# A change to a kernel

A Trainium2 kernel in raw Bass. Each change is traced through the code before it is run; then its result is given, and at the end why.

## The inputs

The reference program's inputs, by name, type and shape:

~~~text
L0_attn_x: float32 [16, 256, 128]
L0_attn_gamma_in: float32 [128]
L0_attn_Wq: float32 [128, 1024]
L0_attn_Wk: float32 [128, 1024]
L0_attn_Wv: float32 [128, 1024]
L0_attn_gnn_w: float32 [2, 64, 64]
L0_attn_gnn_b: float32 [2, 64]
L0_attn_lin_w: float32 [64, 64]
L0_attn_lin_b: float32 [64]
L0_attn_Wo: float32 [1024, 128]
L0_attn_gamma_out: float32 [128]
L0_ffn_norm_weight: float32 [128]
L0_ffn_router_weight: float32 [8, 128]
L0_ffn_gate_up_weight: float32 [8, 704, 128]
L0_ffn_down_weight: float32 [8, 128, 352]
L0_ffn_residual_alpha: float32 []
~~~

## The kernel

This version passes the check below. Parts that the changes do not touch are left out, as marked.

~~~python
from contextlib import ExitStack
import concourse.bass as bass
from concourse import mybir
P = 128
BATCHES, TOKENS, DIM = 16, 256, 128
HEADS, DHEAD = 16, 64
PAIRS = HEADS // 2
TILES = TOKENS // P
HD = HEADS * DHEAD
ALL = BATCHES * TOKENS
EXPERTS, HID = 8, 352
CHOICES = 2
SIDE = TILES * CHOICES
EARLY = BATCHES - 2
ROOM = BATCHES * TILES
FIRST = EARLY * SIDE - EXPERTS
STEPS = BATCHES * SIDE + EXPERTS - 1
DONE = EARLY * SIDE + EXPERTS - 1
BINS = 2 * EXPERTS
RING = 8
CHUNK = 4
CHUNKS_OUT = BATCHES * TILES // CHUNK
CHUNKS_DONE = EARLY * TILES // CHUNK
ROWS = ALL * CHOICES
ROW = DIM + 2
ID, SHARE = DIM, DIM + 1
CLEAR = 8
SLOT_ROWS = (EXPERTS * ROOM + EXPERTS) * P
CHUNKS = [(c, min(P, HID - c)) for c in range(0, HID, P)]
NC = len(CHUNKS)
EPS_LN, EPS_RMS = 1e-5, 1e-6
MASKED = -3.0e38
SCALE = DHEAD ** -0.5
f32, f32r, bf16, u32 = mybir.dt.float32, mybir.dt.float32r, mybir.dt.bfloat16, mybir.dt.uint32
ALU = mybir.AluOpType
ACT = mybir.ActivationFunctionType
X = mybir.AxisListType.X
assert SLOT_ROWS % (CLEAR * P) == 0 and RING % 2 == 0
class Signal:
    def __init__(self, sem, per):
        self.sem, self.per = sem, per
    def wait(self, engine, turn, k):
        engine.wait_ge(self.sem, turn * self.per + k)
def build_program(nc, x, wq, wk, wv, wvT, gnn_w, gnn_b, lin_wT, lin_b, wo, gamma_in, gamma_out,
# ... lines 45 to 47 left out
    def sb(name, shape, dt=f32, where=ctx):
        return where.enter_context(nc.sbuf_tensor(name, shape, dt))
    def sem(name):
        return ctx.enter_context(nc.semaphore(name))
    with ctx:
        bank = [ctx.enter_context(nc.psum_tensor(f"bank{i}", [P, 512], f32)) for i in range(8)]
        x_all = sb("x_all", [P, BATCHES * TILES, DIM])
        y_now = sb("y_now", [P, TILES, DIM])
        ident = sb("ident", [P, P])
        half = sb("half", [P, TILES])
        gout = sb("gout", [P, DIM])
# ... lines 59 to 71 left out
        rs4 = sb("rs4", [P, TILES])
        t4 = sb("t4", [P, TILES, DIM])
        z4 = sb("z4", [P, SIDE, ROW])
        sq4 = sb("sq4", [P, TILES, DIM])
        ss4 = sb("ss4", [P, TILES])
        lg = sb("lg", [P, TILES, EXPERTS])
# ... lines 78 to 99 left out
        upto = sb("upto", [P, EXPERTS, EXPERTS])
        used = sb("used", [P, EXPERTS])
        tiles_full = sb("tiles_full", [P, EXPERTS])
        tiles_early = sb("tiles_early", [P, EXPERTS])
        tiles_all = sb("tiles_all", [P, EXPERTS])
        done = sb("done", [P, EXPERTS])
        last_step = sb("last_step", [P, EXPERTS])
        gap_to = sb("gap_to", [P, EXPERTS])
        passed_by = sb("passed_by", [P, EXPERTS, EXPERTS])
        taken = sb("taken", [P, EXPERTS, ROOM])
        passed = sb("passed", [P, FIRST, EXPERTS])
        upto_bin = sb("upto_bin", [P, BINS, BINS])
        bin_tiles = sb("bin_tiles", [P, BINS])
        bin_start = sb("bin_start", [P, BINS + 1])
        bin_end = sb("bin_end", [P, BINS])
        bin_gap = sb("bin_gap", [P, BINS])
        bin_next = sb("bin_next", [P, BINS])
        step_f = sb("step_f", [P, 2, STEPS])
        step_expert = sb("step_expert", [P, STEPS], u32)
        step_row = sb("step_row", [P, STEPS], u32)
        zin = sb("zin", [P, RING, ROW])
        gu_lo = sb("gu_lo", [P, EXPERTS, 2 * HID], f32r)
        def at(name, shape, dt=f32):
            return sb(name, shape, dt, attn)
        raw = at("raw", [P, 3, HD])
        wvt = at("wvt", [P, PAIRS, P])
        linT = at("linT", [P, P])
        maskf = at("maskf", [P, P])
        before_f = at("before_f", [P, P])
        w_hi = at("w_hi", [P, 2, HD], f32r)
        w_lo = at("w_lo", [P, 2, HD], f32r)
        v_hi = at("v_hi", [P, HD], f32r)
        v_lo = at("v_lo", [P, HD], f32r)
        vnat = at("vnat", [P, TILES, HD])
        ea = at("ea", [P, 3, 2, P])
        eb = at("eb", [P, 3, 2, 2 * P])
        deg = at("deg", [P, 3, 4, DHEAD])
        qk = at("qk", [P, 2, 2 * TOKENS])
        gt0 = at("gt0", [P, PAIRS, 2, TOKENS])
        gt1 = at("gt1", [P, PAIRS, 2, P])
        gvT = at("gvT", [P, PAIRS, TOKENS])
        vT = at("vT", [P, PAIRS, TOKENS])
        aT = at("aT", [P, PAIRS, TOKENS])
        f1T = at("f1T", [P, 4, TOKENS])
        g1 = at("g1", [P, 2, TILES, P])
        dT = at("dT", [P, TOKENS])
        z1 = at("z1", [P, 2, TOKENS])
        z2 = at("z2", [P, 2, TOKENS])
        f2T = at("f2T", [P, 4, TOKENS])
        wo_sb = at("wo_sb", [P, PAIRS, P])
        gw = at("gw", [P, 2, P])
        gb = at("gb", [P, 2])
        cy_hi = at("cy_hi", [P, P], f32r)
        cy_lo = at("cy_lo", [P, P], f32r)
        lwo = at("lwo", [P, PAIRS, P])
        ident_bf = at("ident_bf", [P, P], bf16)
        mask = at("mask", [P, 2, P], bf16)
        idw = at("idw", [P, 2 * P])
        stat = at("stat", [P, TILES, 6])
        mv_ = at("mv_", [P, TILES, 2])
        ve = at("ve", [P, TILES])
        rstd = at("rstd", [P, TILES])
        xh = at("xh", [P, TILES, DIM])
        xn = at("xn", [P, TILES, DIM])
        xt_hi = at("xt_hi", [P, TOKENS], f32r)
        xt_lo = at("xt_lo", [P, TOKENS], f32r)
        nmax = at("nmax", [P, 3, 4])
        ssum = at("ssum", [P, 3, 4])
        den = at("den", [P, 3, 4])
        rs = at("rs", [P, 3, 4])
        wgt = at("wgt", [P, 3, 4])
        attn.close()
        raw_gu = sb("raw_gu", [P, 2, 2 * HID])
        dn = sb("dn", [P, EXPERTS, NC, DIM])
        gu_hi = sb("gu_hi", [P, EXPERTS, 2 * HID], f32r)
        ssg = sb("ssg", [P, 2, HID])
        shT = sb("shT", [P, 2, NC, P])
        zout = sb("zout", [P, RING, DIM])
        sz_hi = sb("sz_hi", [P, 2, P], f32r)
        sz_lo = sb("sz_lo", [P, 2, P], f32r)
        shid = sb("shid", [P, 2, NC * P])
        passed_by_bin = sb("passed_by_bin", [P, BINS, BINS])
        passed_bin = sb("passed_bin", [P, STEPS - FIRST, BINS])
        counted = sb("counted", [P, STEPS - FIRST, BINS])
# ... lines 184 to 187 left out
        w_dn = sem("w_dn")
        k_pads, k_half, k_ident, k_idw = sem("k_pads"), sem("k_half"), sem("k_ident"), sem("k_idw")
        k_consts, k_shape, k_dn0 = sem("k_consts"), sem("k_shape"), sem("k_dn0")
        k_high, k_low, k_vlow, k_casts = sem("k_high"), sem("k_low"), sem("k_vlow"), sem("k_casts")
# ... lines 192 to 238 left out
        def xt(t):
            return slice(t * P, (t + 1) * P)
        def tokens(b):
            return bass.ds(b * TILES, TILES)
        SMALL_ALL = 12 * 16
        FOLD_ALL = 6 * 16
        POWERS = (3, 9, 13)
        NORMED = 14
        GAP, ONE_HOT = 3, 7
        TABLE_FIRST, TABLE_REST = 16, 38
        LOGITS, PLACES = slice(0, TILES * EXPERTS), slice(0, (SIDE + 1) * EXPERTS)
        AUX_Z, AUX_LOGITS, AUX_PLACES = slice(P, 3 * P), slice(3 * P, 3 * P + TILES * EXPERTS), \
            slice(3 * P + TILES * EXPERTS, 3 * P + TILES * EXPERTS + (SIDE + 1) * EXPERTS)
        SCORE_BANKS = (1, 2, 6)
        TURNED_BANKS = (4, 5, 3, 4)
        TILE_SCORES = (slice(0, P), slice(P, 3 * P))
        VALUE_BANKS = (3, 4, 5, 3)
        L1_BANK, L2_IN_BANK, L2_BANK = 0, 2, 1
        MIX, DEG = slice(0, TOKENS), slice(TOKENS, 2 * TOKENS)
        def score_bank(n, a):
            return bank[SCORE_BANKS[(2 * n + a) % 3]]
        def live(j):
            return 0 <= j < STEPS
        def used_before(j, slot):
            return (j - slot + RING - 1) // RING
        BY_POOL = (4, 5)
        block = ctx.enter_context(nc.Block())
        @block.sync
        def _(sp):
# ... lines 268 to 276 left out
            for h in range(2):
                at_ = slice(h * DHEAD, (h + 1) * DHEAD)
                sp.dma_start(linT[at_, at_], lin_wT).then_inc(w_fold, 16)
                sp.dma_start(lb[at_, :], lin_b).then_inc(w_fold, 16)
            for h in range(2):
                at_ = slice(h * DHEAD, (h + 1) * DHEAD)
                for l in range(2):
                    sp.dma_start(gw[at_, l, at_], gnn_w[l]).then_inc(w_small, 16)
                    sp.dma_start(gb[at_, l:l + 1], gnn_b[l:l + 1, :].rearrange("o d -> d o")).then_inc(w_small, 16)
            for dst, src in ((normw[:, :], norm_w), (rtT[:, :], routerT),
                             (gout[:, :], gamma_out.to_broadcast([P, DIM])),
                             (alph[:, :], alpha.to_broadcast([P, 1]))):
                sp.dma_start(dst, src).then_inc(w_small, 16)
            sp.dma_start(x_all[:, TILES:, :], xv[:, TILES:, :]).then_inc(w_x, 16)
# ... lines 291 to 306 left out
            def fetch(k):
                t = slice(k * CHUNK, (k + 1) * CHUNK)
                sp.dma_start(got[:, t, :, :], pv[:, t, :, :]).then_inc(w_got[k], 16)
            def store(k):
                if k in BY_POOL:
                    sp.wait_ge(p_sum, BY_POOL.index(k) + 1)
                else:
                    sp.wait_ge(d_sum, sum(i not in BY_POOL for i in range(k)) + 1)
                t = slice(k * CHUNK, (k + 1) * CHUNK)
                sp.dma_start(ov[:, t, :], x_all[:, t, :]).then_inc(w_out, 16)
            def all_rows(j):
                for slot in range(RING):
                    sp.wait_ge(w_row[slot], 16 * used_before(j, slot))
            def load(j, row):
                if j >= RING:
                    sp.wait_ge(w_row[j % RING], 16 * (j // RING))
                sp.dma_start(zin[:, j % RING, :], slots[bass.ds(row, P), :]).then_inc(w_zin[j % RING], 16)
            load_reg = [sp.alloc_register(f"load_row{i}") for i in range(RING)]
            for j in range(STEPS):
                if j == 0:
                    sp.wait_ge(d_tab, TABLE_FIRST)
                if j == FIRST:
                    sp.wait_ge(d_tab, TABLE_REST)
                    z_free.wait(sp, BATCHES, 0)
                if j % RING == 0:
                    n = min(RING, STEPS - j)
                    sp.load(load_reg[:n], step_row[0:1, j:j + n])
                    rows = [sp.snap(r, min_val=0, max_val=SLOT_ROWS - P) for r in load_reg[:n]]
                load(j, rows[j % RING])
            all_rows(DONE)
            for k in range(CHUNKS_DONE):
                fetch(k)
            for k in range(2):
                store(k)
            all_rows(STEPS)
            for k in range(CHUNKS_DONE, CHUNKS_OUT):
                fetch(k)
            for k in range(2, CHUNKS_OUT):
                store(k)
            sp.wait_ge(w_out, 16 * CHUNKS_OUT)
        @block.gpsimd
        def _(pool):
            nc.gpsimd.memset(half[:, :], -0.5).then_inc(k_half, 1)
            nc.gpsimd.memset(gw[:, :, :], 0.0)
            nc.gpsimd.memset(linT[:, :], 0.0).then_inc(k_pads, 1)
            nc.gpsimd.memset(ident[:, :], 0.0)
            nc.gpsimd.memset(maskf[:, :], 0.0)
            nc.gpsimd.memset(idw[:, :], 0.0).then_inc(k_shape, 1)
            pool.wait_ge(k_shape, 1)
            nc.gpsimd.affine_select(out=ident[:, :], in_=ident[:, :], compare_op=ALU.not_equal, fill=1.0,
                                    base=0, pattern=[[-1, P]], channel_multiplier=1)
            nc.gpsimd.affine_select(out=maskf[:, :], in_=maskf[:, :], compare_op=ALU.is_ge, fill=MASKED,
                                    base=0, pattern=[[-1, P]], channel_multiplier=1).then_inc(k_ident, 1)
            def more_constants():
                nc.gpsimd.affine_select(out=idw[:, P:2 * P], in_=idw[:, P:2 * P], compare_op=ALU.not_equal, fill=1.0,
                                        base=0, pattern=[[-1, P]], channel_multiplier=1).then_inc(k_idw, 1)
            def low_values():
                pool.wait_ge(k_high, 3)
                for h in range(2):
                    cols = slice(h * 512, (h + 1) * 512)
                    nc.gpsimd.tensor_tensor(v_lo[:, cols], raw[:, 2, cols], v_hi[:, cols].bitcast(f32),
                                            ALU.subtract).then_inc(k_vlow, 1)
            def late_constants():
                nc.gpsimd.memset(zero[:, :], 0.0)
                nc.gpsimd.memset(upto_bin[:, :, :], 1.0)
                nc.gpsimd.memset(bin_next[:, :], 1.0)
                nc.gpsimd.memset(before_f[:, :], 1.0)
                nc.gpsimd.memset(upto[:, :, :], 1.0)
                nc.gpsimd.memset(ones_bf[:, :], 1.0)
                nc.gpsimd.memset(eq_bf[:, :, :], 0.0).then_inc(k_shape, 1)
                pool.wait_ge(k_shape, 2)
                nc.gpsimd.memset(bin_next[:, EXPERTS - 1:EXPERTS], 1.0 - EXPERTS)
                nc.gpsimd.memset(bin_next[:, BINS - 1:], 0.0)
                nc.gpsimd.memset(bin_start[:, BINS:], float(EXPERTS * ROOM))
                nc.gpsimd.affine_select(out=upto_bin[:, :, :], in_=upto_bin[:, :, :], compare_op=ALU.is_ge, fill=0.0,
                                        base=0, pattern=[[1, BINS], [-1, BINS]], channel_multiplier=0)
                nc.gpsimd.affine_select(out=before_f[:, :], in_=before_f[:, :], compare_op=ALU.is_gt, fill=0.0,
                                        base=0, pattern=[[1, P]], channel_multiplier=-1)
                nc.gpsimd.affine_select(out=upto[:, :, :], in_=upto[:, :, :], compare_op=ALU.is_ge, fill=0.0,
                                        base=0, pattern=[[1, EXPERTS], [-1, EXPERTS]], channel_multiplier=0)
                nc.gpsimd.iota(zero[:, :].rearrange("p (r d) -> p r d", d=ROW)[:, :, ID].bitcast(u32),
                               pattern=[[1, CLEAR]], base=ROWS, channel_multiplier=CLEAR)
                nc.gpsimd.iota(ids[:, :, :], pattern=[[P * CHOICES, BATCHES * TILES], [1, CHOICES]], base=0,
                               channel_multiplier=CHOICES)
                for o, by, base in ((iot, 1, 0), (first_row, ROOM * P, 0), (next_row, ROOM * P, 0), (tile_from, P, 0),
                                    (tile_to, P, P), (step_no, 1, 0)):
                    last = nc.gpsimd.iota(o[:, :], pattern=[[by, o.shape[1]]], base=base, channel_multiplier=0,
                                          allow_small_or_imprecise_dtypes=True)
                last.then_inc(k_consts, 1)
            def deviation(b, step, d_step):
                d_ln.wait(pool, b, d_step)
                nc.gpsimd.tensor_tensor(rstd[:, :], ve[:, :], half[:, 0:TILES], ALU.pow).then_inc(p_ln.sem, 1)
            def graph(b, n):
                s = n % 3
                d_w.wait(pool, b, n + 1)
                nc.gpsimd.tensor_tensor(ea[:, s], ea[:, s],
                                        wgt[:, s, 0:2].unsqueeze(2).to_broadcast([P, 2, P]), ALU.mult)
                nc.gpsimd.tensor_tensor(eb[:, s], eb[:, s],
                                        wgt[:, s, 2:4].unsqueeze(2).to_broadcast([P, 2, 2 * P]),
                                        ALU.mult).then_inc(p_g.sem, 1)
            def degrees(b, n):
                s = n % 3
                if n >= 3:
                    s_deg.wait(pool, b, n - 2)
                nc.gpsimd.tensor_tensor(deg[:, s], den[:, s, :].unsqueeze(2).to_broadcast([P, 4, DHEAD]),
                                        rs[:, s, :].unsqueeze(2).to_broadcast([P, 4, DHEAD]),
                                        ALU.mult).then_inc(p_deg.sem, 1)
            def token_power(p, i):
                d_st.wait(pool, p, POWERS[i])
                nc.gpsimd.tensor_tensor(rs4[:, :], ve4[:, :], half[:, :], ALU.pow).then_inc(p_st.sem, 1)
            def scatter(p, c):
                nc.gpsimd.indirect_dma_start(slots, bass.IndirectOffsetOnAxis(ap=row_now[:, c:c + 1], axis=0),
                                             z4[:, c, :], None).then_inc(z_free.sem, 16)
            def rows_out(j):
                d_zout.wait(pool, j, 1)
                nc.gpsimd.indirect_dma_start(
                    pairs, bass.IndirectOffsetOnAxis(ap=zin[:, j % RING, ID:ID + 1].bitcast(u32), axis=0),
                    zout[:, j % RING, :], None, bounds_check=ROWS - 1, oob_is_err=False).then_inc(w_row[j % RING], 16)
            def total(k, n):
                t = slice(k * CHUNK, (k + 1) * CHUNK)
                pool.wait_ge(w_got[k], 16)
                nc.gpsimd.tensor_tensor(got[:, t, 0, :], got[:, t, 0, :], got[:, t, 1, :], ALU.add).then_inc(p_part, 1)
                pool.wait_ge(p_part, n + 1)
                nc.gpsimd.tensor_tensor(x_all[:, t, :], x_all[:, t, :], got[:, t, 0, :], ALU.add).then_inc(p_sum, 1)
                pool.wait_ge(p_sum, n + 1)
            def gate_up_low(e):
                pool.wait_ge(k_gu_hi, e + 1)
                nc.gpsimd.tensor_tensor(gu_lo[:, e, :], raw_gu[:, e % 2, :], gu_hi[:, e, :].bitcast(f32),
                                        ALU.subtract).then_inc(k_gu_lo, 1)
# ... lines 436 to 521 left out
        def _(pe):
            def product(o, st, mo, first, last, **more):
                nc_mm = nc.tensor.matmul
                return nc_mm(o, st, mo, start=first, stop=last, **more)
            def product3(o, st_hi, st_lo, mo_hi, mo_lo, first=True, last=True, **more):
                product(o, st_hi, mo_lo, first, False, **more)
                product(o, st_lo, mo_hi, False, False, **more)
                return product(o, st_hi, mo_hi, False, last, **more)
            def folded_lin(part):
                if part == 0:
                    pe.wait_ge(w_fold, FOLD_ALL)
                else:
                    pe.wait_ge(k_kept, 1)
                for g in range(4 * part, 4 * part + 4):
                    mm = product(bank[7][:, (g % 4) * P:(g % 4 + 1) * P], linT[:, :], wo_sb[:, g, :], True, True)
                mm.then_inc(k_fold, 1)
            def folded_rest():
                pe.wait_ge(k_kept, 2)
                for g in range(PAIRS):
                    product(bank[7][:, 0:P], wvt[:, g, :], wo_sb[:, g, :], g == 0, g == PAIRS - 1)
                for g in range(PAIRS):
                    mm = product(bank[7][:, P:P + 1], wo_sb[:, g, :], lb[:, :], g == 0, g == PAIRS - 1)
                mm.then_inc(k_fold, 1)
            def x_transposed(b, earlier):
                d_ln.wait(pe, b, 8)
                if earlier is not None:
                    a_exp.wait(pe, earlier, 2 * PAIRS - 1)
                for t in range(TILES):
                    mm = nc.tensor.transpose(bank[6][:, xt(t)], xn[:, t, :], ident[:, :])
                mm.then_inc(s_xt.sem, 1)
            def values(b, c, earlier):
# ... lines 553 to 562 left out
                if c == 3:
                    a_v.wait(pe, b, 1)
                cols = slice(h * 512, (h + 1) * 512)
                product3(bank[VALUE_BANKS[c]][:, :], xt_hi[:, xt(t)], xt_lo[:, xt(t)],
                         v_hi[:, cols], v_lo[:, cols]).then_inc(s_v.sem, 1)
            def queries_keys(b, n, earlier=None):
                if n == 0:
                    if earlier is not None:
                        d_z1.wait(pe, earlier, PAIRS)
                    a_xt.wait(pe, b, 1)
                    d_xt.wait(pe, b, 1)
                else:
                    a_qk.wait(pe, b, n)
                cols = slice(n * P, (n + 1) * P)
                product3(bank[0][:, 0:TOKENS], w_hi[:, 0, cols], w_lo[:, 0, cols], xt_hi[:, :], xt_lo[:, :])
                product3(bank[0][:, TOKENS:], w_hi[:, 1, cols], w_lo[:, 1, cols],
                         xt_hi[:, :], xt_lo[:, :]).then_inc(s_qk.sem, 1)
            def scores(b, n, before=None, routed=None):
                a_qk.wait(pe, b, n + 1)
                if n == 0 and before is not None:
                    d_z2.wait(pe, before, PAIRS)
                    a_g1.wait(pe, before, PAIRS)
                if n == 1 and routed is not None:
                    d_ch.wait(pe, routed, 1)
                if n >= 1:
                    a_exp.wait(pe, b, 2 * n - 1)
                q, k = qk[:, n % 2, 0:TOKENS], qk[:, n % 2, TOKENS:]
                for a in range(2):
                    diagonal = score_bank(n, a)[:, :].rearrange("p (t j) -> p t j", t=2)[:, :, 0:P]
                    product(diagonal, ident_bf[:, :], mask[:, :, :], True, False, skip_group_check=True)
                for t in range(TILES):
                    for a in range(2):
                        rows = slice(a * DHEAD, (a + 1) * DHEAD)
                        mm = product(score_bank(n, a)[:, TILE_SCORES[t]], q[rows, xt(t)], k[rows, 0:(t + 1) * P],
                                     False, True, skip_group_check=True)
                mm.then_inc(s_s.sem, 1)
            def values_transposed(b, i):
                a_v.wait(pe, b, (2, 3, 4, 4)[i])
                if i == 3:
                    a_vt.wait(pe, b, 1)
                o = bank[TURNED_BANKS[i]]
                for m in range(2):
                    n = 2 * i + m
                    for t in range(TILES):
                        mm = nc.tensor.transpose(o[:, m * TOKENS + t * P:m * TOKENS + (t + 1) * P],
                                                 vnat[:, t, n * P:(n + 1) * P], ident[:, :])
                mm.then_inc(s_vt.sem, 1)
            def transposes(b, n):
                s = n % 3
                p_g.wait(pe, b, n + 1)
                if n >= 1:
                    a_gt.wait(pe, b, n)
                else:
                    a_vt.wait(pe, b, 4)
                for a in range(2):
                    nc.tensor.transpose(bank[3][:, a * TOKENS:a * TOKENS + P], ea[:, s, a, :], ident[:, :])
                    nc.tensor.transpose(bank[3][:, a * TOKENS + P:(a + 1) * TOKENS], eb[:, s, a, 0:P], ident[:, :])
                for a in range(2):
                    mm = nc.tensor.transpose(bank[4][:, a * P:(a + 1) * P], eb[:, s, a, P:], ident[:, :])
                mm.then_inc(s_t.sem, 1)
            def mixed(o, left, n):
                for tile, moving, cols in ((0, gt0, slice(0, TOKENS)), (1, gt1, slice(P, TOKENS))):
                    for a in range(2):
                        rows = slice(a * DHEAD, (a + 1) * DHEAD)
                        mm = product(o[rows, cols], left(tile, a), moving[:, n, a, :], tile == 0,
                                     tile == 1, skip_group_check=True)
                return mm
            def differences(b, n):
                a_gt.wait(pe, b, n + 1)
                if n >= 1:
                    a_d.wait(pe, b, n)
                mixed(bank[5][:, MIX], lambda t, a: vnat[:, t, n * P + a * DHEAD:n * P + (a + 1) * DHEAD], n)
            def degrees(b, n):
                p_deg.wait(pe, b, n + 1)
                for t in range(TILES):
                    mm = nc.tensor.transpose(
                        bank[5][:, DEG][:, xt(t)],
                        deg[:, n % 3, 2 * t:2 * t + 2, :].rearrange("p a c -> p (a c)"), ident[:, :])
                mm.then_inc(s_deg.sem, 1)
            def output_natural(b):
                d_yT.wait(pe, b, 1)
                for t in range(TILES):
                    mm = nc.tensor.transpose(bank[7][:, xt(t)], yT[:, xt(t)], ident[:, :])
                mm.then_inc(s_yn.sem, 1)
            def layer1(b, n):
                if isinstance(b, int) and b == 0 and n == 0:
                    pe.wait_ge(w_small, SMALL_ALL)
                a_d.wait(pe, b, n + 1)
                if n == 0:
                    a_qk.wait(pe, b, PAIRS)
                else:
                    d_z1.wait(pe, b, n)
                product(bank[L1_BANK][:, 0:TOKENS], gw[:, 0, :], gvT[:, n, :], True, True).then_inc(s_f1.sem, 1)
            def layer2_in(b, n):
                a_f1.wait(pe, b, n + 1)
                if n >= 1:
                    a_g1.wait(pe, b, n)
                for t in range(TILES):
                    mm = product(bank[L2_IN_BANK][:, xt(t)], f1T[:, n % 4, xt(t)], gw[:, 1, :], True, True)
                mm.then_inc(s_g1.sem, 1)
            def layer2(b, n):
                a_g1.wait(pe, b, n + 1)
                if n >= 1:
                    d_z2.wait(pe, b, n)
                mixed(bank[L2_BANK][:, 0:TOKENS],
                      lambda t, a: g1[:, n % 2, t, a * DHEAD:(a + 1) * DHEAD], n).then_inc(s_h2.sem, 1)
            def output_start(b, before, routed):
                if routed is not None:
                    pe.wait_ge(d_pre, routed + 1)
                if before is not None:
                    d_y.wait(pe, before, 1)
                else:
                    pe.wait_ge(k_cy, 2)
                product3(bank[7][:, 0:TOKENS], cy_hi[:, :], cy_lo[:, :], xt_hi[:, :], xt_lo[:, :], last=False)
            def output_graph(b, n):
                a_f2.wait(pe, b, n + 1)
                product(bank[7][:, 0:TOKENS], lwo[:, n, :], f2T[:, n % 4, :], False, False).then_inc(s_og.sem, 1)
            def output_attended(b, n):
                d_a.wait(pe, b, n + 1)
                mm = product(bank[7][:, 0:TOKENS], wo_sb[:, n, :], aT[:, n, :], False, n == PAIRS - 1)
                if n == PAIRS - 1:
                    mm.then_inc(s_y.sem, 1)
# ... lines 685 to 796 left out
            def tokens_transposed(p, o, free=None):
                d_st.wait(pe, p, NORMED)
                if free is not None:
                    d_xt.wait(pe, free, 1)
                for t in range(TILES):
                    mm = nc.tensor.transpose(o[:, xt(t)], z4[:, t, 0:DIM], ident[:, :])
                mm.then_inc(s_zt.sem, 1)
            def logits(p, o):
                if isinstance(p, int) and p == BATCHES - 1:
                    pe.wait_ge(d_zt, 1)
                else:
                    a_zt.wait(pe, p, 1)
                for t in range(TILES):
                    mm = product(o[:, t * EXPERTS:(t + 1) * EXPERTS], zT[:, xt(t)], rtT[:, :], True, True)
                mm.then_inc(s_lg.sem, 1)
            def places(p, o, free=None):
                d_ch.wait(pe, p, ONE_HOT)
                if free is not None:
                    d_y.wait(pe, free, 1)
                o = o.rearrange("p (c e) -> p c e", e=EXPERTS)
                product(o, before_bf[:, :], eq_bf[:, :, :], True, False, skip_group_check=True)
                for c in range(SIDE):
                    mm = product(o[:, c + 1:, :], ones_bf[:, :],
                                 eq_bf[:, c:c + 1, :].to_broadcast([P, SIDE - c, EXPERTS]), False, c == SIDE - 1,
                                 skip_group_check=True)
                mm.then_inc(s_pre.sem, 1)
            expert_reg = [pe.alloc_register(f"expert{i}") for i in range(4)]
            def load_expert(j):
                pe.load([expert_reg[j % 4]], step_expert[0:1, j:j + 1])
                return pe.snap(expert_reg[j % 4], min_val=0, max_val=EXPERTS - 1)
            def slots_transposed(j):
                pe.wait_ge(w_zin[j % RING], 16 * (j // RING + 1))
                nc.tensor.transpose(bank[4][:, 0:P], zin[:, j % RING, 0:DIM], ident[:, :]).then_inc(s_tz.sem, 1)
            def sorted_gate_up(j, e):
                d_zlo.wait(pe, j, 1)
                if j >= 2:
                    d_hid.wait(pe, j - 2, 1)
                def half_of(w, part):
                    return w[:, bass.ds(e, 1), part * HID:(part + 1) * HID].rearrange("p o h -> p (o h)")
                for part in range(2):
                    mm = product3(bank[2 * part + j % 2][:, 0:HID], sz_hi[:, j % 2, :], sz_lo[:, j % 2, :],
                                  half_of(gu_hi, part), half_of(gu_lo, part))
                    mm.then_inc(s_gu.sem, 1)
            def hidden_transposed(j):
                d_hid.wait(pe, j, 1)
                if j >= 2:
                    a_ht.wait(pe, j - 2, 1)
                for c in range(NC):
                    mm = nc.tensor.transpose(bank[5 + j % 2][:, xt(c)], shid[:, j % 2, xt(c)], ident[:, :])
                mm.then_inc(s_ht.sem, 1)
            def routed(k):
                p, last = BATCHES - 2, BATCHES - 1
                if k == 0:
                    logits(p, bank[7][:, AUX_LOGITS])
                if k == 4:
                    places(p, bank[7][:, AUX_PLACES])
                if k == 19:
                    tokens_transposed(last, bank[7][:, AUX_Z])
                if k == 21:
                    logits(last, bank[7][:, AUX_LOGITS])
                if k == 25:
                    places(last, bank[7][:, AUX_PLACES])
            def sorted_down(j, e):
                a_ht.wait(pe, j, 1)
                if j >= 1:
                    d_zout.wait(pe, j - 1, 1)
                routed(j)
                for c in range(NC):
                    mm = product(bank[7][:, 0:DIM], shT[:, j % 2, c, :],
                                 dn[:, bass.ds(e, 1), c, :].rearrange("p o d -> p (o d)"), c == 0, c == NC - 1)
                mm.then_inc(s_down.sem, 1)
            def sorted_stage():
# ... lines 869 to 879 left out
                for j in range(STEPS + 2):
# ... lines 881 to 895 left out
                    if live(j - 1):
                        hidden_transposed(j - 1)
            pe.wait_ge(k_ident, 1)
            x_transposed(0, None)
            pe.wait_ge(k_low, 2)
# ... lines 901 to 919 left out
        def _(act):
            def copy(o, i, **more):
                return nc.scalar.activation(o, i, ACT.Copy, **more)
            def high_weights():
                for n, o, scale in ((0, w_hi[:, 0, :], 1.0), (1, w_hi[:, 1, :], SCALE), (2, v_hi[:, :], 1.0)):
                    act.wait_ge(w_raw[n], 16)
                    copy(o, raw[:, n, :], scale=scale).then_inc(k_high, 1)
            def folded_lin(part):
                act.wait_ge(k_fold, part + 1)
                copy(lwo[:, 4 * part:4 * part + 4, :],
                     bank[7][:, :].rearrange("p (g n) -> p g n", g=4)).then_inc(k_kept, 1)
            def x_high(b):
                s_xt.wait(act, b, 1)
                copy(xt_hi[:, :], bank[6][:, 0:TOKENS], scale=gin[:, :]).then_inc(a_xt.sem, 1)
            def values(b, c):
                s_v.wait(act, b, c + 1)
                t, h = c % 2, c // 2
                copy(vnat[:, t, h * 512:(h + 1) * 512], bank[VALUE_BANKS[c]][:, :]).then_inc(a_v.sem, 1)
            def queries_keys(b, n):
                s_qk.wait(act, b, n + 1)
                copy(qk[:, n % 2, :], bank[0][:, :]).then_inc(a_qk.sem, 1)
            def exps(b, n, a):
                d_max.wait(act, b, 2 * n + 1 + a)
                if n >= 3 and a == 0:
                    s_t.wait(act, b, n - 2)
                s = n % 3
                for t, e in ((0, ea), (1, eb)):
                    i = 2 * t + a
                    done = nc.scalar.activation(e[:, s, a, :], score_bank(n, a)[:, TILE_SCORES[t]], ACT.Exp,
                                                bias=nmax[:, s, i:i + 1], accum_out=ssum[:, s, i:i + 1])
                done.then_inc(a_exp.sem, 1)
            def values_transposed(b, i):
                s_vt.wait(act, b, i + 1)
                copy(vT[:, 2 * i:2 * i + 2, :],
                     bank[TURNED_BANKS[i]][:, :].rearrange("p (n i) -> p n i", n=2)).then_inc(a_vt.sem, 1)
            def graph(b, n):
                s_t.wait(act, b, n + 1)
                copy(gt0[:, n, :, :], bank[3][:, :].rearrange("p (a i) -> p a i", a=2))
                copy(gt1[:, n, :, :], bank[4][:, 0:2 * P].rearrange("p (a i) -> p a i", a=2)).then_inc(a_gt.sem, 1)
            def mixed_values(b, n):
                d_a.wait(act, b, n + 1)
                copy(gvT[:, n, :], bank[5][:, MIX]).then_inc(a_d.sem, 1)
            def gelu1(b, n):
                if isinstance(b, int) and b == 0 and n == 0:
                    act.wait_ge(w_small, SMALL_ALL)
                d_z1.wait(act, b, n + 1)
                if n >= 4:
                    d_z2.wait(act, b, n - 3)
                nc.scalar.activation(f1T[:, n % 4, :], z1[:, n % 2, :], ACT.Gelu,
                                     bias=gb[:, 0:1]).then_inc(a_f1.sem, 1)
            def layer2_in(b, n):
                s_g1.wait(act, b, n + 1)
                if n >= 2:
                    s_h2.wait(act, b, n - 1)
                copy(g1[:, n % 2, :, :],
                     bank[L2_IN_BANK][:, 0:TOKENS].rearrange("p (t d) -> p t d", t=TILES)).then_inc(a_g1.sem, 1)
            def gelu2(b, n):
                d_z2.wait(act, b, n + 1)
                if n >= 4:
                    s_og.wait(act, b, n - 3)
                nc.scalar.activation(f2T[:, n % 4, :], z2[:, n % 2, :], ACT.Gelu,
                                     bias=gb[:, 1:2]).then_inc(a_f2.sem, 1)
# ... lines 982 to 1067 left out
            def tokens_transposed(p, o):
                s_zt.wait(act, p, 1)
                copy(zT[:, :], o[:, 0:TOKENS], scale=normw[:, :]).then_inc(a_zt.sem, 1)
            def shares_ratio(p):
                d_ch.wait(act, p, GAP)
                nc.scalar.activation(ratio[:, :], gap[:, :], ACT.Exp, scale=-1.0).then_inc(a_ratio.sem, 1)
            def slots_high(j):
                s_tz.wait(act, j, 1)
                if j >= 2:
                    s_gu.wait(act, 2 * (j - 2), 2)
                copy(sz_hi[:, j % 2, :], bank[4][:, 0:P], scale=normw[:, :]).then_inc(a_zh.sem, 1)
            def silu(j):
                s_gu.wait(act, 2 * j, 1)
                if j >= 2:
                    d_hid.wait(act, j - 2, 1)
                nc.scalar.activation(ssg[:, j % 2, :], bank[j % 2][:, 0:HID], ACT.Silu).then_inc(a_silu.sem, 1)
            def hidden_transposed(j):
                s_ht.wait(act, j, 1)
                if j >= 2:
                    s_down.wait(act, j - 2, 1)
                copy(shT[:, j % 2, :, :],
                     bank[5 + j % 2][:, 0:NC * P].rearrange("p (c n) -> p c n", c=NC)).then_inc(a_ht.sem, 1)
# ... lines 1090 to 1099 left out
                    if j == 3:
                        shares_ratio(BATCHES - 2)
                    if j == 24:
                        shares_ratio(BATCHES - 1)
            act.wait_ge(k_half, 1)
            copy(warm[:, :], half[:, 0:1])
            high_weights()
            act.wait_ge(w_gin, 16)
            x_high(0)
            queries_keys(0, 0)
            values(0, 0)
            queries_keys(0, 1)
            batch(0, None, None, 1)
            batch(1, 0, None, 2)
            with act.Fori(2, BATCHES - 1) as b:
                batch(b, b - 1, b - 2, b + 1)
            batch(BATCHES - 1, BATCHES - 2, BATCHES - 3, None)
            sorted_stage()
        @block.vector
        def _(dve):
            V = nc.vector
            def low_weights(n):
                dve.wait_ge(k_high, n + 1)
                V.scalar_tensor_tensor(w_lo[:, n, :], raw[:, n, :], (1.0, SCALE)[n], w_hi[:, n, :].bitcast(f32),
                                       ALU.mult, ALU.subtract).then_inc(k_low, 1)
            def mask_casts():
                dve.wait_ge(k_ident, 1)
                V.tensor_copy(ident_bf[:, :], ident[:, :])
                for a in range(2):
                    done = V.tensor_copy(mask[:, a, :], maskf[:, :])
                done.then_inc(k_casts, 1)
            def before_cast():
                dve.wait_ge(k_consts, 1)
                V.tensor_copy(before_bf[:, :], before_f[:, :]).then_inc(k_casts, 1)
            def folded_values():
                dve.wait_ge(k_fold, 3)
                V.tensor_copy(yb[:, :], bank[7][:, P:P + 1])
                V.tensor_copy(cy_hi[:, :], bank[7][:, 0:P]).then_inc(k_cy, 1)
                dve.wait_ge(k_cy, 1)
                V.tensor_tensor(cy_lo[:, :], bank[7][:, 0:P], cy_hi[:, :].bitcast(f32),
                                ALU.subtract).then_inc(k_cy, 1)
            def small_weights():
                dve.wait_ge(w_small, SMALL_ALL)
                V.tensor_scalar(alph[:, :], alph[:, :], -0.5, 2.0, ALU.max, ALU.min).then_inc(k_alph, 1)
                dve.wait_ge(k_alph, 1)
            def wait_ahead(signal, turn, k):
                signal.wait(dve, turn, k)
                V.memset(hold[:, :], 0.0)
            def stats(b, src, step):
                for t in range(TILES):
                    done = V.bn_stats(stat[:, t, :], src(t))
                done.then_inc(d_ln.sem, 1)
            def aggregate(b, step):
                wait_ahead(d_ln, b, step)
                for t in range(TILES):
                    done = V.bn_aggr(mv_[:, t, :], stat[:, t, :])
                done.then_inc(d_ln.sem, 1)
                d_ln.wait(dve, b, step + 1)
                V.tensor_scalar(ve[:, :], mv_[:, :, 1], EPS_LN, None, ALU.add).then_inc(d_ln.sem, 1)
            def normalise(b, step, power, o, src):
                p_ln.wait(dve, b, power)
                for t in range(TILES):
                    done = V.tensor_scalar(o[:, t, :], src(t), mv_[:, t, 0:1], rstd[:, t:t + 1],
                                           ALU.subtract, ALU.mult)
                done.then_inc(d_ln.sem, 1)
            def x_tile(b):
                return lambda t: x_all[:, bass.ds(b * TILES + t, 1), :].rearrange("p o d -> p (o d)")
# ... lines 1167 to 1180 left out
            def x_low(b):
                a_xt.wait(dve, b, 1)
                V.scalar_tensor_tensor(xt_lo[:, :], bank[6][:, 0:TOKENS], gin[:, :],
                                       xt_hi[:, :].bitcast(f32), ALU.mult, ALU.subtract).then_inc(d_xt.sem, 1)
            def maxima(b, n, a):
                s_s.wait(dve, b, n + 1)
                for t in range(TILES):
                    i = 2 * t + a
                    done = V.tensor_reduce(nmax[:, n % 3, i:i + 1], score_bank(n, a)[:, TILE_SCORES[t]], X, ALU.max,
                                           negate=True)
                done.then_inc(d_max.sem, 1)
            def adjacency(b, n):
# ... lines 1193 to 1197 left out
                for a in range(2):
                    V.scalar_tensor_tensor(ea[:, s, a, :], ident[:, :], ssum[:, s, a:a + 1], ea[:, s, a, :],
                                           ALU.mult, ALU.max, accum_out=den[:, s, a:a + 1])
                for a in range(2):
# ... lines 1202 to 1205 left out
            def weights(b, n):
                s = n % 3
                d_e.wait(dve, b, n + 1)
                V.reciprocal(wgt[:, s, :], den[:, s, :]).then_inc(d_w.sem, 1)
            def difference(b, n):
                s_deg.wait(dve, b, n + 1)
                V.tensor_tensor(dT[:, :], bank[5][:, MIX], vT[:, n, :], ALU.subtract).then_inc(d_d.sem, 1)
            def attended(b, n):
                d_d.wait(dve, b, n + 1)
                V.tensor_tensor(aT[:, n, :], bank[5][:, DEG], dT[:, :], ALU.mult).then_inc(d_a.sem, 1)
            def output_bias(b):
                s_y.wait(dve, b, 1)
                V.tensor_scalar(yT[:, :], bank[7][:, 0:TOKENS], yb[:, :], None, ALU.add).then_inc(d_yT.sem, 1)
            def output_kept(b):
                s_yn.wait(dve, b, 1)
                V.tensor_copy(y_now[:, :, :],
                              bank[7][:, 0:TOKENS].rearrange("p (t d) -> p t d", t=TILES)).then_inc(d_y.sem, 1)
            def layer1_out(b, n):
                s_f1.wait(dve, b, n + 1)
                if n >= 2:
                    a_f1.wait(dve, b, n - 1)
                V.tensor_tensor(z1[:, n % 2, :], bank[L1_BANK][:, 0:TOKENS], vT[:, n, :], ALU.add).then_inc(d_z1.sem, 1)
            def layer2_out(b, n):
                s_h2.wait(dve, b, n + 1)
                if n >= 2:
                    a_f2.wait(dve, b, n - 1)
                V.tensor_tensor(z2[:, n % 2, :], bank[L2_BANK][:, 0:TOKENS], f1T[:, n % 4, :],
                                ALU.add).then_inc(d_z2.sem, 1)
            def gate_up_high(e):
                dve.wait_ge(w_gu[e % 2], 16 * (e // 2 + 1))
                if e == 0:
                    s_qk.wait(dve, BATCHES - 1, PAIRS)
                V.tensor_copy(gu_hi[:, e, :], raw_gu[:, e % 2, :]).then_inc(k_gu_hi, 1)
# ... lines 1239 to 1385 left out
                def __init__(self, steps, turn, n):
                    self.steps, self.turn, self.n = steps, turn, n
                def done(self, ins):
                    self.n += 1
                    ins.then_inc(self.steps.sem, 1)
                def ready(self):
                    self.steps.wait(dve, self.turn, self.n)
                def ready_ahead(self):
                    wait_ahead(self.steps, self.turn, self.n)
# ... lines 1395 to 1397 left out
                def tile(whole, t):
                    return whole[:, bass.ds(p * TILES + t, 1), :].rearrange("p o d -> p (o d)")
                def y(t):
                    return y_now[:, t, :]
                def x(t):
                    return tile(x_all, t)
                def moments(src, s):
                    if s.n:
                        s.ready_ahead()
                    for t in range(TILES):
                        last = V.bn_stats(st4[:, t, :], src(t))
                    s.done(last)
                def variances(s):
                    s.ready_ahead()
                    for t in range(TILES):
                        last = V.bn_aggr(mv4[:, t, :], st4[:, t, :])
                    s.done(last)
                    s.ready()
                    s.done(V.tensor_scalar(ve4[:, :], mv4[:, :, 1], EPS_LN, None, ALU.add))
                def normalised(src, s, power):
                    p_st.wait(dve, p, power)
                    for t in range(TILES):
                        last = V.tensor_scalar(t4[:, t, :], src(t), mv4[:, t, 0:1], rs4[:, t:t + 1],
                                               ALU.subtract, ALU.mult)
                    s.done(last)
# ... lines 1423 to 1471 left out
            def take_logits(p, o):
                s_lg.wait(dve, p, 1)
                Steps(d_ch, p, 0).done(V.tensor_copy(lg[:, :, :], o.rearrange("p (t e) -> p t e", t=TILES)))
# ... lines 1475 to 1504 left out
                    def w(r):
                        return z4[:, r * TILES:(r + 1) * TILES, SHARE]
# ... lines 1507 to 1516 left out
            def take_places(p, o):
                s_pre.wait(dve, p, 1)
                V.tensor_copy(pre_sb[:, :, :], o.rearrange("p (c e) -> p c e", e=EXPERTS)).then_inc(d_pre, 1)
# ... lines 1520 to 1537 left out
                def __init__(self, n):
                    self.n = n
                def then(self, ins):
                    self.n += 1
                    ins.then_inc(d_tab, 1)
                def ready(self):
                    dve.wait_ge(d_tab, self.n)
                def tiles_of(self, o, edge, compare):
                    self.then(V.tensor_tensor(taken[:, :, :], used[:, :].unsqueeze(2).to_broadcast([P, EXPERTS, ROOM]),
                                              edge[:, :].unsqueeze(1).to_broadcast([P, EXPERTS, ROOM]), compare))
                    self.ready()
                    self.then(V.tensor_reduce(o[:, :], taken[:, :, :], X, ALU.add))
                    self.ready()
                def counts(self):
                    self.ready()
                    self.then(V.tensor_tensor(used[:, :], next_row[:, :], first_row[:, :], ALU.subtract))
                    self.ready()
            REST = STEPS - FIRST
# ... lines 1556 to 1661 left out
            def slots_low(j):
                a_zh.wait(dve, j, 1)
                V.scalar_tensor_tensor(sz_lo[:, j % 2, :], bank[4][:, 0:P], normw[:, :],
                                       sz_hi[:, j % 2, :].bitcast(f32), ALU.mult, ALU.subtract).then_inc(d_zlo.sem, 1)
            def sorted_hidden(j):
                s_gu.wait(dve, 2 * j, 2)
                a_silu.wait(dve, j, 1)
                if j >= 2:
                    s_ht.wait(dve, j - 2, 1)
                V.tensor_tensor(shid[:, j % 2, 0:HID], bank[2 + j % 2][:, 0:HID], ssg[:, j % 2, :],
                                ALU.mult).then_inc(d_hid.sem, 1)
            def slots_out(j):
                s_down.wait(dve, j, 1)
                if j >= RING:
                    dve.wait_ge(w_row[j % RING], 16 * (j // RING))
                V.tensor_scalar(zout[:, j % RING, :], bank[7][:, 0:DIM], zin[:, j % RING, SHARE:SHARE + 1], None,
                                ALU.mult).then_inc(d_zout.sem, 1)
            def last_transposed(o):
                s_zt.wait(dve, BATCHES - 1, 1)
                V.tensor_scalar(zT[:, :], o, normw[:, :], None, ALU.mult).then_inc(d_zt, 1)
            def taken_from_bank(k):
                p, last = BATCHES - 2, BATCHES - 1
                if k == 0:
                    take_logits(p, bank[7][:, AUX_LOGITS])
                if k == 4:
                    take_places(p, bank[7][:, AUX_PLACES])
                if k == 19:
                    last_transposed(bank[7][:, AUX_Z])
                if k == 21:
                    take_logits(last, bank[7][:, AUX_LOGITS])
                if k == 25:
                    take_places(last, bank[7][:, AUX_PLACES])
# ... lines 1694 to 1707 left out
            def total(k, n):
                t = slice(k * CHUNK, (k + 1) * CHUNK)
                dve.wait_ge(w_got[k], 16)
                V.tensor_tensor(got[:, t, 0, :], got[:, t, 0, :], got[:, t, 1, :], ALU.add).then_inc(d_part, 1)
                dve.wait_ge(d_part, n + 1)
                V.tensor_tensor(x_all[:, t, :], x_all[:, t, :], got[:, t, 0, :], ALU.add).then_inc(d_sum, 1)
# ... lines 1714 to 1749 left out
def kernel(**inputs):
# ... lines 1751 to 1763 left out
    args = {n: nc.dram_tensor(f"in_{n}", v.shape, f32, kind="ExternalInput").ap() for n, v in given.items()}
    slots = nc.dram_tensor("slots", (SLOT_ROWS, ROW), f32, kind="Internal").ap()
    pairs = nc.dram_tensor("pairs", (ROWS + CLEAR * P, DIM), f32, kind="Internal").ap()
    out = nc.dram_tensor("out", (ALL, DIM), f32, kind="ExternalOutput").ap()
# ... lines 1768 to 1771 left out
~~~

## The check

Each version is built for the chip and then run in the instruction-level simulator with its race detector on. The run must end, and the outputs must be finite and agree with the reference within bounds. A version can fail by a data race, a semaphore race, a deadlock, NaN or inf, wrong values, a read of memory that it has not written, or a refusal by the build. The simulator fills memory that was never written with NaN and refuses most reads of bytes that still belong to an earlier tile.

## Change 1, to the kernel above

~~~diff
--- before.py
+++ after.py
@@ -124,7 +124,7 @@
         raw = at("raw", [P, 3, HD])
         wvt = at("wvt", [P, PAIRS, P])
         linT = at("linT", [P, P])
-        maskf = at("maskf", [P, P])
+        maskf = at("maskf", [P, 2, 2, DHEAD], bf16)
         before_f = at("before_f", [P, P])
         w_hi = at("w_hi", [P, 2, HD], f32r)
         w_lo = at("w_lo", [P, 2, HD], f32r)
@@ -152,8 +152,8 @@
         cy_hi = at("cy_hi", [P, P], f32r)
         cy_lo = at("cy_lo", [P, P], f32r)
         lwo = at("lwo", [P, PAIRS, P])
-        ident_bf = at("ident_bf", [P, P], bf16)
-        mask = at("mask", [P, 2, P], bf16)
+        pick = at("pick", [P, 2, P], bf16)
+        mask = at("mask", [P, 2, TILES, DHEAD], bf16)
         idw = at("idw", [P, 2 * P])
         stat = at("stat", [P, TILES, 6])
         mv_ = at("mv_", [P, TILES, 2])
@@ -350,13 +350,15 @@
             nc.gpsimd.memset(gw[:, :, :], 0.0)
             nc.gpsimd.memset(linT[:, :], 0.0).then_inc(k_pads, 1)
             nc.gpsimd.memset(ident[:, :], 0.0)
-            nc.gpsimd.memset(maskf[:, :], 0.0)
+            nc.gpsimd.memset(maskf[:, :, :, :], 0.0)
+            nc.gpsimd.memset(pick[:, :, :], 0.0)
             nc.gpsimd.memset(idw[:, :], 0.0).then_inc(k_shape, 1)
             pool.wait_ge(k_shape, 1)
             nc.gpsimd.affine_select(out=ident[:, :], in_=ident[:, :], compare_op=ALU.not_equal, fill=1.0,
                                     base=0, pattern=[[-1, P]], channel_multiplier=1)
-            nc.gpsimd.affine_select(out=maskf[:, :], in_=maskf[:, :], compare_op=ALU.is_ge, fill=MASKED,
-                                    base=0, pattern=[[-1, P]], channel_multiplier=1).then_inc(k_ident, 1)
+            nc.gpsimd.affine_select(out=maskf[:, :, :, :], in_=maskf[:, :, :, :], compare_op=ALU.is_ge, fill=MASKED,
+                                    base=0, pattern=[[-DHEAD, 2], [-1, 2], [-1, DHEAD]],
+                                    channel_multiplier=1).then_inc(k_ident, 1)
             def more_constants():
                 nc.gpsimd.affine_select(out=idw[:, P:2 * P], in_=idw[:, P:2 * P], compare_op=ALU.not_equal, fill=1.0,
                                         base=0, pattern=[[-1, P]], channel_multiplier=1).then_inc(k_idw, 1)
@@ -587,9 +589,12 @@
                 if n >= 1:
                     a_exp.wait(pe, b, 2 * n - 1)
                 q, k = qk[:, n % 2, 0:TOKENS], qk[:, n % 2, TOKENS:]
-                for a in range(2):
-                    diagonal = score_bank(n, a)[:, :].rearrange("p (t j) -> p t j", t=2)[:, :, 0:P]
-                    product(diagonal, ident_bf[:, :], mask[:, :, :], True, False, skip_group_check=True)
+                for h in range(2):
+                    for a in range(2):
+                        rows = slice(a * DHEAD, (a + 1) * DHEAD)
+                        diagonal = score_bank(n, a)[:, :].rearrange("p (t j) -> p t j", t=TILES)
+                        product(diagonal[:, :, h * DHEAD:(h + 1) * DHEAD], pick[rows, h, :],
+                                mask[rows, h, :, :], h == 0, False, skip_group_check=True)
                 for t in range(TILES):
                     for a in range(2):
                         rows = slice(a * DHEAD, (a + 1) * DHEAD)
@@ -1124,9 +1129,14 @@
                                        ALU.mult, ALU.subtract).then_inc(k_low, 1)
             def mask_casts():
                 dve.wait_ge(k_ident, 1)
-                V.tensor_copy(ident_bf[:, :], ident[:, :])
                 for a in range(2):
-                    done = V.tensor_copy(mask[:, a, :], maskf[:, :])
+                    rows = slice(a * DHEAD, (a + 1) * DHEAD)
+                    V.tensor_copy(pick[rows, 0, 0:DHEAD], ident[rows, rows])
+                    V.tensor_copy(pick[rows, 1, DHEAD - 1:P - 1], ident[rows, rows])
+                    V.tensor_copy(pick[rows, 1, 0:DHEAD - 1],
+                                  ident[rows, a * DHEAD:a * DHEAD + 1].to_broadcast([DHEAD, DHEAD - 1]))
+                    done = V.tensor_copy(mask[rows, :, :, :],
+                                         maskf[rows, a, :, :].unsqueeze(2).to_broadcast([DHEAD, 2, TILES, DHEAD]))
                 done.then_inc(k_casts, 1)
             def before_cast():
                 dve.wait_ge(k_consts, 1)
~~~

### Trace

**Step 1. The hunks.**
- `maskf`: f32 `[P, P]` becomes bf16 `[P, 2, 2, 64]`, indexed (partition, a, h, j).
- `ident_bf` (256 B) is replaced by `pick` `[P, 2, P]` bf16 (512 B). `mask` becomes `[P, 2, TILES, 64]` bf16, indexed (partition, h, t, j).
- Pool: memset of the new `maskf`, memset of `pick`, and a three-dimension `affine_select` that still increments `k_ident`.
- PE `scores`: two K=128 mask products become four K=64 products over (h, a), into `score_bank(n, a)`.
- DVE `mask_casts`: eight copies replace three, with one increment of `k_casts`.

**Step 2. Sizes and the overlay.** `maskf` is 128·4 = 512 B before and 256·2 = 512 B after. `mask` stays at 512 B. `pick` adds 256 B over `ident_bf`. The declarations of persistent tensors are partly left out, so no total can be formed; the growth is small. After `attn.close()` new tensors reuse these bytes. Counting from `raw`, `raw_gu` (5632), `dn` (12288), `gu_hi` (22528) and the rest through `counted` end near 59,520 B. `pick` starts near 141,900 B. Everything below it keeps its address, so the printed phase-two tensors overlay the same attention tensors as before. Lines 184 to 187 are left out and may hold more.

**Step 3. Values of `maskf`.** The affine value is p − 64·A − h − j; where it is ≥ 0 the 0.0 stays, otherwise MASKED is filled. The copy takes `maskf[rows, a, :, :]`, so A = a and k = p − 64a runs 0..63. For h=0, 0 is kept when j ≤ k. For h=1, 0 is kept when j ≤ k − 1. Row k=0 of h=1 is entirely masked, and row k=63 masks only j=63. −3e38 lies in bf16 range, and the old `mask` was bf16 too.

**Step 4. Values of `pick`.** h=0: `pick[rows, 0, 0:DHEAD]` is `ident[rows, rows]`, the 64×64 identity for a=0 and for a=1; columns 64..127 keep the memset zero. h=1: columns 63..126 hold the identity, so query 63+k picks row k. Columns 0..62 hold column 64a of `ident`, which is 1 only at k=0. Column 127 keeps zero. Every element is written before use.

**Step 5. Does the product equal the causal mask?**
- Query 0, h=0: row 0 masks keys 1..63. h=1: row 0 masks keys 64..127. Correct.
- Query 63: h=0 row 63 masks nothing. h=1 uses row 0, all masked. Correct.
- Query 64: h=0 adds nothing. h=1 row 1 keeps j=0 (key 64) and masks 65 onward. Correct.
- Query 126: row 63 masks only key 127. Query 127: no row, nothing masked. Correct.

Both a halves carry the same content, and each head's bank receives one complete mask. The terms that are not picked are 0 times a finite number, so no NaN arises.

**Step 6. Output columns.** `diagonal` views 512 columns as t=2 of 256. For h=0 the product writes 0:64 and 256:320; for h=1, 64:128 and 320:384. These are tile 0 keys 0..127 and the diagonal half of tile 1's slice 128:384. The output shape `[128, 2, 64]` matches the moving operand `[64, 2, 64]`, 128 columns in one bank.

**Step 7. Can the second mask product lose or double data?** For each bank h=0 has start True and h=1 start False. The Trainium skill's PSUM page says that `first_mm` clears the bits of the whole bank over the written quadrants, and that a later matmul overwrites where the bit is clear. Columns 64:128 and 320:384 are clear at h=1, so they are overwritten. The scores then add onto 0:128 and 256:384 and overwrite 128:256. No second start occurs in the bank for that pair.

**Step 8. Could two row tiles collide in one bank?** The same page warns that different row tiles must not write one bank together. a=0 uses partitions 0..63 and `score_bank(n,0)`; a=1 uses 64..127 and `score_bank(n,1)`. n=0 gives banks 1 and 2; n=1 gives 6 and 1; n=2 gives 2 and 6; n=7 gives indices 14%3=2 and 15%3=0, banks 6 and 1. Within a turn each bank sees one row tile for masks and scores. Bank 1 changes tile from n=0 to n=1, but `a_exp.wait(pe, b, 2 * n - 1)` waits for 1, the exps of (0,0), which read the finished matmul. At n=2, the value 3 covers (0,1) in bank 2 and (1,0) in bank 6. All waits stand above the new loop, so the reuse orders hold.

**Step 9. Pool ordering.** Is the `pick` memset finished before DVE writes it? It precedes the `idw` memset that carries `k_shape`; pool waits for `k_shape` 1 before `affine_select`, whose second instance increments `k_ident`. The Trainium skill's GPSIMD page has each core take its shares in sequence, and an instruction is complete when all cores are, so `idw` completing implies `pick` completed. The affine_selects work in place on each partition, and `dve.wait_ge(k_ident, 1)` covers `ident`, `maskf` and `pick`.

**Step 10. DVE copies.** The three `pick` writes cover disjoint columns per half, and none is read on DVE. `k_casts` rides on the last copy for a=1; VectorE is a strict FIFO with a drain between ops, so the seven before it have finished. Inputs and outputs of each copy start in the same quadrant, 0 or 64. Starting `pick` at element 63 is 126 B past an aligned row: legal for bf16, merely outside a packed mode. `unsqueeze(2)` gives `[64, 2, 1, 64]`, broadcast to `[64, 2, 2, 64]`, matching `mask[rows]`; three free dimensions remain. The PE wait on `k_casts` is not printed, but the increment count is unchanged.

**Step 11. Operand rules.** `pick[rows, h, :]` and `mask[rows, h, :, :]` start at the same partition, 0 or 64, as `q[rows]` and `k[rows]` do. Both are bf16. The bf16 affine_select has three pattern entries for three free dimensions; the Trainium skill does not state a limit on it, and no printed line breaks one.

**Step 12. Forecast.** No fault was found. The riskiest new access is the h=1 accumulation into a bank opened at h=0; `h == 0` as the start flag closes it, together with bank separation by a. What remains open is 256 B of space and the builder's acceptance of the longer affine pattern. The version is expected to pass.

Verdict before the run: it passes the check (chance of passing: 88 in 100).

### Result

The version passed the check. It also gave the right result on a Trainium2 chip.

## Why change 1 passed

A near version failed with a data race:

~~~text
RaceCondition: Serialization hazard (Pool instruction with Q7 core 4 reading SBUF partitions 64-79 then Pool instruction with Q7 core 0 reading SBUF partitions 64-79): the earlier instruction is Pool instruction #13 and engine Pool is only synchronized with Pool instructions through #11 when the current instruction issues; two Q7 cores both reading, or both writing, the same 16 SBUF partitions at the same time can corrupt data and hang the Pool engine (seen on trn2 hardware). Make the Pool engine wait for the earlier instruction's completion before it issues the current one.
Earlier instruction:
[cut]
~~~

From that version to this one (the hunks that bear on the fault; 2 others are left out):

~~~diff
--- before.py
+++ after.py
@@ -351,23 +351,13 @@
             nc.gpsimd.memset(linT[:, :], 0.0).then_inc(k_pads, 1)
             nc.gpsimd.memset(ident[:, :], 0.0)
-            nc.gpsimd.memset(maskf[:, :, :], 0.0)
-            nc.gpsimd.memset(pickf[:, :, :], 0.0)
+            nc.gpsimd.memset(maskf[:, :, :, :], 0.0)
+            nc.gpsimd.memset(pick[:, :, :], 0.0)
             nc.gpsimd.memset(idw[:, :], 0.0).then_inc(k_shape, 1)
             pool.wait_ge(k_shape, 1)
             nc.gpsimd.affine_select(out=ident[:, :], in_=ident[:, :], compare_op=ALU.not_equal, fill=1.0,
                                     base=0, pattern=[[-1, P]], channel_multiplier=1)
-            for a in range(2):
-                rows = slice(a * DHEAD, (a + 1) * DHEAD)
-                nc.gpsimd.affine_select(out=pickf[rows, 0, 0:DHEAD], in_=pickf[rows, 0, 0:DHEAD],
-                                        compare_op=ALU.not_equal, fill=1.0, base=0, pattern=[[-1, DHEAD]],
-                                        channel_multiplier=1)
-                nc.gpsimd.affine_select(out=pickf[rows, 1, DHEAD - 1:P - 1], in_=pickf[rows, 1, DHEAD - 1:P - 1],
-                                        compare_op=ALU.not_equal, fill=1.0, base=0, pattern=[[-1, DHEAD]],
-                                        channel_multiplier=1)
-                nc.gpsimd.memset(pickf[a * DHEAD:a * DHEAD + 1, 1, 0:DHEAD - 1], 1.0)
-                last = nc.gpsimd.affine_select(out=maskf[rows, :, :], in_=maskf[rows, :, :], compare_op=ALU.is_ge,
-                                               fill=MASKED, base=0, pattern=[[-1, 2], [-1, DHEAD]],
-                                               channel_multiplier=1)
-            last.then_inc(k_ident, 1)
+            nc.gpsimd.affine_select(out=maskf[:, :, :, :], in_=maskf[:, :, :, :], compare_op=ALU.is_ge, fill=MASKED,
+                                    base=0, pattern=[[-DHEAD, 2], [-1, 2], [-1, DHEAD]],
+                                    channel_multiplier=1).then_inc(k_ident, 1)
             def more_constants():
                 nc.gpsimd.affine_select(out=idw[:, P:2 * P], in_=idw[:, P:2 * P], compare_op=ALU.not_equal, fill=1.0,
@@ -1140,7 +1130,12 @@
             def mask_casts():
                 dve.wait_ge(k_ident, 1)
-                V.tensor_copy(pick[:, :, :], pickf[:, :, :])
-                for t in range(TILES):
-                    done = V.tensor_copy(mask[:, :, t, :], maskf[:, :, :])
+                for a in range(2):
+                    rows = slice(a * DHEAD, (a + 1) * DHEAD)
+                    V.tensor_copy(pick[rows, 0, 0:DHEAD], ident[rows, rows])
+                    V.tensor_copy(pick[rows, 1, DHEAD - 1:P - 1], ident[rows, rows])
+                    V.tensor_copy(pick[rows, 1, 0:DHEAD - 1],
+                                  ident[rows, a * DHEAD:a * DHEAD + 1].to_broadcast([DHEAD, DHEAD - 1]))
+                    done = V.tensor_copy(mask[rows, :, :, :],
+                                         maskf[rows, a, :, :].unsqueeze(2).to_broadcast([DHEAD, 2, TILES, DHEAD]))
                 done.then_inc(k_casts, 1)
             def before_cast():
~~~

The easy place to break was the Pool set-up after `pool.wait_ge(k_shape, 1)`. There this version runs only two compute instructions before `k_ident`, both from partition 0 over all 128: the `ident` select and `out=maskf[:, :, :, :]`. With equal start partitions, each Q7 core keeps the same 16 partitions, so nothing crosses cores. The pattern `[[-DHEAD, 2], [-1, 2], [-1, DHEAD]]` makes that possible: its first dimension computes both halves' offsets on every partition. DVE then takes the matching half with `maskf[rows, a, :, :]`, after `dve.wait_ge(k_ident, 1)`, and builds `pick` from `ident`.

The near version issued selects on `pickf[rows, ...]` and `maskf[rows, ...]` with `rows` starting at 64 and no wait between them. Cores count from the operand's start, so core 0 reads 64-79 there, while core 4 reads 64-79 in a full-range instruction. The message prints exactly these two roles. The likely pair is the `ident` select, the only full-range reader after the wait, and the first a=1 `pickf` select. The rule comes from the message and the settled core mapping.

Masking also holds: `h == 0` starts each bank once, and h=1 overwrites cleared columns (PSUM page).

The trace in hindsight. The forecast was right. Steps 3 to 5 decide the values and steps 7 and 8 the banks; their numbers recount, as do 59,520 B and the start near 141,900 B in step 2. Step 9 closes the Pool writes with "each core take its shares in sequence" but never asks which start partition each operand has, the risk that the near version shows; full-range operands close it. Step 10 leans on a "drain between ops" for "the seven before it have finished"; the Vector page says the DRAIN is no data-visibility fence, so that ground is weak. The pass settles the doubts of step 12, the 256 B and the three-entry pattern, for build and simulator, and the chip result was right too. The PE wait on `k_casts` rested on left-out lines.

To carry over. When masks or constants are built per partition half on Pool, compare the start partition of each operand with those of the Pool instructions not yet waited for: where their partition ranges overlap, starts 0 and 64 put two Q7 cores on the same 16 partitions. Full-range selects with the half carried in the pattern, and the half slices taken on VectorE behind a semaphore, avoid it.
